# A change to a kernel

A Trainium2 kernel in Tile. Each change is traced through the code before it is run; then its result is given, and at the end why.

## The inputs

From the reference program:

~~~python
kernel_name = 'mk_adj_preln_d2_adj_512_a450c2'
def setup_inputs(seed: int = 0):
    np.random.seed(seed)
    _w = jnp.asarray
    def _rec_inputs():
        import jax
        import jax.numpy as jnp
        _gk = jax.random.key(seed)
        x = -0.0002928 + 1 * jax.random.normal(jax.random.fold_in(_gk, 1), (128, 128, 512), jnp.float32)
        _a = jax.random.bernoulli(jax.random.fold_in(_gk, 2), 0.03125, (128, 128, 128))
        _a = jnp.logical_or(_a, jnp.swapaxes(_a, -1, -2))
        _a = jnp.logical_or(_a, jnp.eye(128, dtype=bool))
        _af = _a.astype(jnp.float32)
        _af = _af * jax.random.uniform(jax.random.fold_in(_gk, 3), (128, 128, 128), jnp.float32, 0.05, 1)
        adj = _af
        _nm = jnp.ones((128, 128), dtype=bool)
        nodemask = jnp.where(_nm, 1.0, 0.0).astype(jnp.float32)
        return x, adj, nodemask
    x, adj, nodemask = _rec_inputs()
    def _L0_gnn_setup():
        import jax, jax.numpy as jnp
        import numpy as np
        B, N, DIN, DOUT, K = (4, 2048, 512, 512, 3)
        key = jax.random.key(seed)
        ks = jax.random.split(key, 8)
        X = jax.random.normal(ks[0], (B, N, DIN), dtype=jnp.float32)
        A = jax.random.uniform(ks[1], (B, N, N), dtype=jnp.float32)
        Wv = jax.random.normal(ks[2], (DIN, DOUT), dtype=jnp.float32) * 0.02
        bv = jax.random.normal(ks[3], (DOUT,), dtype=jnp.float32) * 0.02
        aw = jax.random.normal(ks[4], (2 * DOUT, 1), dtype=jnp.float32) * 0.05
        ab = jax.random.normal(ks[5], (1,), dtype=jnp.float32) * 0.05
        Wk = jax.random.normal(ks[6], (K, DIN, DOUT), dtype=jnp.float32) * 0.02
        bk = jax.random.normal(ks[7], (K, DOUT), dtype=jnp.float32) * 0.02
        return {'X': X, 'A': A, 'Wv': Wv, 'bv': bv, 'aw': aw, 'ab': ab, 'Wk': Wk, 'bk': bk}
    _L0_gnn_all = _L0_gnn_setup()
    _L0_gnn_in = {k: v for k, v in _L0_gnn_all.items() if k in ('Wv', 'bv', 'aw', 'ab', 'Wk', 'bk', )}
    del _L0_gnn_all
    def _L1_gnn_setup():
        import jax, jax.numpy as jnp
        import numpy as np
        B, N, IN_DIM, ATT_DIM = (2, 8192, 512, 512)
        key = jax.random.key(seed)
        k1, k2, k3, k4 = jax.random.split(key, 4)
        X = jax.random.normal(k1, (B, N, IN_DIM), dtype=jnp.float32)
        adj = jax.random.uniform(k2, (B, N, N), dtype=jnp.float32)
        mask = jnp.ones((B, N), dtype=jnp.float32)
        Wqk = jax.random.normal(k3, (IN_DIM, 2 * ATT_DIM), dtype=jnp.float32) / np.sqrt(IN_DIM)
        Wv = jax.random.normal(k4, (IN_DIM, IN_DIM), dtype=jnp.float32) / np.sqrt(IN_DIM)
        return {'X': X, 'adj': adj, 'mask': mask, 'Wqk': Wqk, 'Wv': Wv}
    _L1_gnn_all = _L1_gnn_setup()
    _L1_gnn_in = {k: v for k, v in _L1_gnn_all.items() if k in ('Wqk', 'Wv', )}
    del _L1_gnn_all
    return {
        "x": x,
        "adj": adj,
        "nodemask": nodemask,
        "L0_gnn_Wv": _L0_gnn_in["Wv"],
        "L0_gnn_bv": _L0_gnn_in["bv"],
        "L0_gnn_aw": _L0_gnn_in["aw"],
        "L0_gnn_ab": _L0_gnn_in["ab"],
        "L0_gnn_Wk": _L0_gnn_in["Wk"],
        "L0_gnn_bk": _L0_gnn_in["bk"],
        "L1_gnn_Wqk": _L1_gnn_in["Wqk"],
        "L1_gnn_Wv": _L1_gnn_in["Wv"],
    }
~~~

## The kernel

This version passes the check below. Parts that the changes do not touch are left out, as marked.

~~~python
from contextlib import ExitStack
from functools import partial
import concourse.bass as bass
import concourse.tile as tile
from concourse import mybir
from concourse.masks import make_identity
from concourse._compat import with_exitstack
FP = mybir.dt.float32
AF = mybir.ActivationFunctionType
OP = mybir.AluOpType
AX = mybir.AxisListType
@with_exitstack
def kernel_body(
    ctx: ExitStack,
    tc: tile.TileContext,
    x: bass.AP,
    adj: bass.AP,
    nodemask: bass.AP,
    wv0: bass.AP,
    bv0: bass.AP,
    aw: bass.AP,
    ab: bass.AP,
    wk: bass.AP,
    bk: bass.AP,
    wqk: bass.AP,
    wv1: bass.AP,
    out: bass.AP,
):
    nc = tc.nc
    B, N, D = x.shape
    K = wk.shape[0]
    P = 128
    DC = D // P
    HC = DC // 2
    HD = D // 2
    G = 2
    S32 = 32
    Q = P // S32
    NP = B // G
    EPS = 1e-5
    W2 = HD + 1
    WP = W2 + 3
    assert N == P and B <= P and B % G == 0 and D == 4 * P and K == 3
    NQ = NP // 2
    assert NP % 2 == 0
    const = ctx.enter_context(tc.tile_pool(name="const", bufs=1))
    small = ctx.enter_context(tc.tile_pool(name="small", bufs=3))
    psum = ctx.enter_context(tc.tile_pool(name="psum", bufs=1, space=bass.MemoryType.PSUM))
    dram = ctx.enter_context(tc.tile_pool(name="dram", bufs=3, space=bass.MemoryType.DRAM))
    kept = ctx.enter_context(tc.tile_pool(name="kept", bufs=1))
    layer0 = ExitStack()
    wpool = layer0.enter_context(tc.tile_pool(name="weights0", bufs=1))
    loads = layer0.enter_context(tc.tile_pool(name="loads", bufs=4))
    lefts = layer0.enter_context(tc.tile_pool(name="lefts", bufs=3))
    front = layer0.enter_context(tc.tile_pool(name="front", bufs=2))
    prep_ctx = ExitStack()
    prep = prep_ctx.enter_context(tc.tile_pool(name="prep", bufs=1, side="right"))
    setup_ctx = ExitStack()
    setup = setup_ctx.enter_context(tc.tile_pool(name="setup", bufs=1, side="right"))
    done = {}
    a1, b1, c1, e1, a2, b2, c2, e2 = (psum.tile([P, D], FP, name=n) for n in
                                      ("a1", "b1", "c1", "e1", "a2", "b2", "c2", "e2"))
    set1, set2 = (a1, b1, c1, e1), (a2, b2, c2, e2)
    def behind(what, op, *args, **how):
        with tc.issue_after(done[what]):
            return op(*args, **how)
    def ordered(op, *args, **how):
        with tc.issue_after(done["mm"]):
            done["mm"] = op(*args, **how).ins
    def bcast(ap, offset, n):
        return bass.AP(tensor=ap.tensor, offset=ap.offset + offset, ap=[[0, P], [1, n]])
    xg, ag, agb = {}, {}, {}
    def load_x(p, queue=nc.sync):
        xg[p] = loads.tile([P, G, D], FP, name="xg")
        queue.dma_start(xg[p], x[p * G:(p + 1) * G].rearrange("b n d -> n b d"))
    def load_adj(p):
        s = slice(p * G, (p + 1) * G)
        ag[p] = loads.tile([P, G, N], FP, name="ag", bufs=3)
        nc.sync.dma_start(ag[p], adj[s].rearrange("b n m -> n b m"))
        agb[p] = loads.tile([P, G, Q, S32], FP, name="agb", bufs=2)
        v = adj[s].rearrange("g (q b) (c i) -> c b (g q) i", b=S32, i=S32)
        for c in range(Q):
            nc.gpsimd.dma_start(agb[p][c * S32:(c + 1) * S32].rearrange("p g q i -> p (g q) i"), v[c])
    nc.scalar.preload_act_table_set("natural_log_exp_and_others")
    n2 = DC * 2 * W2
    w2 = kept.tile([P, n2 + 4 * HC * WP], FP, name="w2")
    r2 = w2[:, :n2].rearrange("p (c o) -> p c o", c=DC)
    t2 = w2[:, n2:].rearrange("p (t c o) -> p t c o", t=4, c=HC)[:, :, :, :W2]
    r10 = wpool.tile([P, DC, 2, D], FP, name="r10")
    t10 = wpool.tile([P, 4, HC, D], FP, name="t10")
    rl = prep.tile([P, DC, 2, D], FP, name="rl")
    tl = prep.tile([P, 4, HC, D], FP, name="tl")
    wqk_sb = tl.rearrange("p t c o -> p (t c o)").rearrange("p (c o) -> p c o", c=DC)
    wv0_sb = t10[:, :2].rearrange("p t c o -> p (t c) o")
    wqt = setup.tile([P, DC, Q, DC, S32], FP, name="wqt")
    wkt = setup.tile([P, DC, D], FP, name="wkt")
    aw_bc = setup.tile([P, 2, D], FP, name="aw_bc")
    awj = setup.tile([P, S32], FP, name="awj")
    bkj = setup.tile([P, 2, S32], FP, name="bkj")
    awt = setup.tile([P, S32], FP, name="awt")
    bkt = setup.tile([P, 2, S32], FP, name="bkt")
    nm = setup.tile([B, N], FP, name="nm")
# ... lines 103 to 112 stand in the diff
    nc.gpsimd.dma_start(nm, nodemask)
    nc.gpsimd.dma_start(bkj[:, 0], blocks32(bk, 0, Q, S32))
    nc.gpsimd.dma_start(bkj[:, 1], blocks32(bk, 2 * D, 2 * Q, D // S32))
    ident = const.tile([P, P], FP, name="ident")
    make_identity(nc, ident)
    eps = const.tile([P, 1], FP, name="eps")
    nc.vector.memset(eps, EPS)
    ones = const.tile([P, P], FP, name="ones")
    nc.vector.memset(ones, 1.0)
    bias_a = wpool.tile([P, 2, HD], FP, name="bias_a")
    bias_e = wpool.tile([P, 2, HD], FP, name="bias_e")
    nc.gpsimd.memset(bias_a[:, 0], 0.0)
    nc.gpsimd.memset(bias_e[:, 0], 0.0)
    wcols = [const.tile([P, S32], FP, name=f"wcol{i}") for i in range(3)]
    for t in wcols:
        nc.gpsimd.memset(t, 0.0)
    def rows(dst, w, chunks=range(DC), queue=nc.sync):
        for f in chunks:
# ... lines 131 to 147 stand in the diff
        done["spread"] = nc.tensor.transpose(dst, col.to_broadcast([P, P]), ident).ins
    def combine_steps(r, t):
        def step(i, a, b):
            done["right"] = nc.vector.tensor_sub(t[i], a, b).ins
        return [partial(step, 0, r[0, 1], r[0, 0]), partial(step, 1, r[1, 1], t[0]),
                partial(step, 2, r[1, 1], r[0, 1]), partial(step, 3, r[1, 0], t[1])]
    def combined(r, t):
        return dict(zip((5, 6, 7, 4, 1, 2, 3), t + [r[0, 0], r[1, 0], r[1, 1]]))
    def combine(r, t):
        for step in combine_steps(r, t):
            step()
        return combined(r, t)
    def halves(r, n):
        return {(kh, nh): r[:, kh * HC:(kh + 1) * HC, ..., nh * n:(nh + 1) * n]
                for kh in range(2) for nh in range(2)}
    def pairs(t):
        return [t[:, i].rearrange("p c (k o) -> p c k o", k=2) for i in range(4)]
    cz = const.tile([P, 1], FP, name="cz")
    maskT = const.tile([P, B], FP, name="maskT")
    wscale = const.tile([P, B], FP, name="wscale")
    def warm_whole(bank):
        with tc.issue_after(done["mm"]):
            done["mm"] = nc.tensor.matmul(bank.rearrange("p (k n) -> p k n", n=P), ones,
                                          ones[:, None, :].to_broadcast([P, D // P, P]), start=True, stop=True).ins
    def warm(times, bank, start=True):
        for _ in range(times):
            with tc.issue_after(done["mm"]) if "mm" in done else ExitStack():
                done["mm"] = nc.tensor.matmul(bank[:, :P], ones, ones, start=start, stop=True,
                                              skip_group_check=True).ins
    def over_partitions(dst, col, n):
        return nc.vector.transpose(dst.rearrange("p (j r) -> p j r", r=S32), col[:, :, None].to_broadcast([P, n, S32]))
    def attention_vector_columns():
        done["wk"] = behind("wk", nc.vector.transpose, awt, awj).ins
    def attention_vector(a):
        n = D // S32
        done["wk"] = behind("wk", over_partitions, aw_bc[:, a], awt[:, a * n:(a + 1) * n], n).ins
    def attention_columns():
        ucol = setup.tile([P, 2, DC], FP, name="ucol")
        for f in range(DC):
            for a in range(2):
                junk = front.tile([P, D], FP, name="junk", bufs=1)
                done["u"] = nc.vector.scalar_tensor_tensor(
                    junk, wv0_sb[:, f], 1.0, aw_bc[:, a, :], op0=OP.mult, op1=OP.mult, accum_out=ucol[:, a, f:f + 1]).ins
        for a in range(2):
            at = a * (W2 + HD)
            done["u"] = behind("u", nc.vector.tensor_copy, r2[:, :, at:at + 1], ucol[:, a, :, None]).ins
    ccol = small.tile([P, 2], FP, name="ccol", bufs=1)
    def constant_columns():
        for a in range(2):
            behind("right", nc.vector.scalar_tensor_tensor, awc[:, a], awc[:, a], 1.0, bvc, op0=OP.mult,
                   op1=OP.mult, accum_out=ccol[:, a:a + 1])
        done["right"] = behind("right", nc.vector.tensor_copy, c1[:, D - 1:], ab_bc).ins
    def attention_constant():
        for a in range(2):
            ordered(nc.tensor.matmul, c1[:, D - 1:], ones, ccol[:, a:a + 1], start=False, stop=(a == 1),
                    skip_group_check=True)
        nc.vector.tensor_copy(cz, c1[:, D - 1:])
    def masks():
        ordered(nc.tensor.transpose, c1[:, :B], nm, ident[:B, :B])
        nc.scalar.copy(maskT, c1[:, :B])
        nc.scalar.activation(wscale, maskT, AF.Copy, scale=float(D) ** -0.5)
    def bias_columns():
        n = HD // S32
        v = bkt[:, 0, :2 * n]
        behind("wk", nc.vector.transpose, bkt.rearrange("p s j -> p (s j)"), bkj.rearrange("p s r -> p (s r)"))
        nc.vector.tensor_add(v, v, bkt[:, 0, 2 * n:])
        nc.vector.tensor_add(v, v, bkt[:, 1, :2 * n])
        done["wk"] = nc.vector.tensor_sub(v[:, n:], v[:, n:], v[:, :n]).ins
    def bias():
# ... lines 217 to 242 stand in the diff
            st = small.tile([P, 6], FP, name="st")
            nc.vector.bn_stats(st, src[:, j, :])
            done["aggr"] = nc.vector.bn_aggr(mv[:, j, :], st).ins
        mean, var = mv[:, :, 0], mv[:, :, 1]
        r = small.tile([P, 6, G], FP, name="r")
        behind(gate, nc.scalar.activation, r[:, 0], var, AF.Ln, bias=eps)
        done["ln"] = nc.scalar.activation(r[:, 1], r[:, 0], AF.Exp, scale=-0.5).ins
        if middle:
            middle()
        behind(last if middle else "warm", nc.vector.tensor_mul, r[:, 2], r[:, 1], r[:, 1])
        nc.vector.scalar_tensor_tensor(r[:, 3], var, EPS, r[:, 2], op0=OP.add, op1=OP.mult)
        nc.vector.tensor_scalar(r[:, 4], r[:, 3], -0.5, 1.5, op0=OP.mult, op1=OP.add)
        rs = small.tile([P, 2, G], FP, name="rs")
        nc.vector.tensor_mul(rs[:, 0], r[:, 1], r[:, 4])
        done["rs"] = nc.vector.scalar_tensor_tensor(rs[:, 1], mean, -1.0, rs[:, 0], op0=OP.mult, op1=OP.mult).ins
        return rs
    def norm_relu(src, permuted=False, rs=None):
        rs = statistics(src) if rs is None else rs
        h = front.tile([P, G, D], FP, name="h")
        for j in range(G):
            to, at = h[:, j, :], src[:, j, :]
            if permuted:
                to, at = unpermuted(to), at.rearrange("p (c f a) -> p c f a", c=DC, f=Q)
            done["h"] = nc.scalar.activation(to, at, AF.Relu, bias=rs[:, 1, j:j + 1], scale=rs[:, 0, j:j + 1]).ins
        return h
    def unpermuted(h):
        return h.rearrange("p (f c a) -> p c f a", c=DC, f=Q)
    HV, LEFT, Y2, PZ, T, TT, X1, HV2, FW = ({} for _ in range(9))
    H2D, ATD, X1D = ([dram.tile(shape, FP, name=f"{name}{p}", bufs=1) for p in range(NP)]
                     for name, shape in (("h2d", [G, P, D]), ("atd", [P, G, N]), ("x1d", [G, P, D])))
    FD = [dram.tile([P, 8, G, HC, N], FP, name=f"fd{q}", bufs=1) for q in range(NQ)]
    FACTORS = (1, 5, 2, 6, 3, 7, 4)
    SLOT = {1: 0, 5: 1, 2: 2, 6: 3, 4: 5, 3: 6, 7: 7}
    L21 = 4
    def by_blocks(h, hd=None):
        hd = dram.tile([G, P, D], FP, name="hd") if hd is None else hd
        nc.sync.dma_start(hd.rearrange("g n d -> n g d"), h)
        hv = front.tile([P, G, Q, P], FP, name="hv")
        v = hd.rearrange("g (q b) (c i) -> c b (g q) i", b=S32, i=P)
        for c in range(DC):
            at = hv[c * S32:(c + 1) * S32].rearrange("p g q i -> p (g q) i")
            done["hv"] = nc.sync.dma_start(at, v[c]).ins
        return hv
    def transposed(hv, dst):
        for j in range(G):
            nc.vector.transpose(dst[:, j].rearrange("p f (n b) -> p f n b", n=Q),
                                hv[:, j].rearrange("p n (f a) -> p f n a", f=Q))
    def transposed_by_pe(h, dst, banks):
        for j in range(G):
            pt = banks[j].rearrange("p (f n) -> p f n", f=Q)
            for f in range(Q):
                ordered(nc.tensor.transpose, pt[:, f, :], h[:, j, f * P:(f + 1) * P], ident)
            (nc.vector.tensor_copy if j else nc.scalar.copy)(dst[:, j], pt)
    def left_sums(hT):
        blocks = {(j, kh): hT[:, j, kh * HC:(kh + 1) * HC].rearrange("p c n -> p (c n)")
                  for j in range(G) for kh in range(2)}
        s = lefts.tile([P, 4, HC * N], FP, name="sx")
        nc.vector.tensor_add(s[:, 0], blocks[1, 0], blocks[1, 1])
        nc.vector.tensor_sub(s[:, 1], s[:, 0], blocks[0, 0])
        nc.vector.tensor_sub(s[:, 2], blocks[0, 0], blocks[1, 0])
        done["left"] = nc.vector.tensor_sub(s[:, 3], blocks[0, 1], s[:, 1]).ins
        return dict(zip((5, 6, 7, 3, 1, 2, 4), [s[:, i] for i in range(4)] +
                        [blocks[0, 0], blocks[0, 1], blocks[1, 1]]))
    def strassen(banks, left, right, s, first, ends, steps={}, gate="warm", second="warm", seventh="warm"):
        w = right[1].shape[2:]
        a, b, c, e = (t[:, :w[0]] if len(w) == 1 else t for t in banks)
        def product(bank, i, start=False):
            if len(w) > 1:
                bank = bank.rearrange("p (k o) -> p k o", k=w[0])
            for k in range(HC):
                ordered(nc.tensor.matmul, bank, left[i][:, k * P:(k + 1) * P], right[i][:, k],
                        start=(start and k == 0), stop=(k == HC - 1), skip_group_check=True)
# ... lines 315 to 317 left out
        done["ba"] = behind(second, nc.scalar.copy, b, a).ins
        product(e, 5, first)
        done["s"] = behind(gate, nc.scalar.copy, s[:, 0], e).ins
        product(b, 6)
        done["u2"] = behind("s", nc.scalar.copy, c, b).ins
# ... lines 323 to 325 left out
        done["s7"] = behind(seventh, nc.scalar.copy, s[:, 1], c).ins
# ... lines 327 to 331 left out
    def norm0(p, rs=None):
        h = norm_relu(xg[p], rs=rs)
        HV[p] = by_blocks(h)
    def begin(p):
        hT = lefts.tile([P, G, DC, N], FP, name="x")
        transposed(HV.pop(p), hT)
        LEFT[p] = left_sums(hT)
    def for_layer1(p):
        q, second = divmod(p, 2)
        if p == 0:
            FW[0] = left.tile([P, 8, G, HC, N], FP, name="fw")
        f = FW[0]
        blocks, hv = f[:, L21:SLOT[4] + 1] if second else f[:, 0:SLOT[2] + 1:2], HV2.pop(p)
        for j in range(G):
            for k in range(2):
                done["c12"] = nc.vector.transpose(blocks[:, k, j].rearrange("p f (n b) -> p f n b", n=Q),
                                                  hv[:, j].rearrange("p n (k f a) -> p k f n a", k=2, f=HC)[:, k]).ins
# ... lines 349 to 360 left out
        at = {o: fv[:, i] for o, i in SLOT.items()}
# ... lines 362 to 365 left out
    def y2(p, steps={}, gate=None, after="ln"):
        add = partial(behind, gate, nc.vector.tensor_add) if gate else nc.vector.tensor_add
        y = Y2[p] = front.tile([P, G, 2, WP], FP, name="y2")[:, :, :, :W2]
        s = front.tile([P, 2, WP * 2], FP, name="s", bufs=1)[:, :, :W2]
        def y00(a):
            done["y00"] = behind(after if gate else "warm", nc.scalar.copy, y[:, 0, 0], a).ins
        def y10(c):
            done["y10"] = nc.scalar.copy(y[:, 1, 0], c).ins
        strassen(set2, LEFT[p], right2, s, True, {
# ... lines 375 to 378 left out
        if p > 1:
            t = small.tile([P, G, S32], FP, name="pzt", bufs=1)
            behind(gate or "warm", nc.vector.transpose, t, y[:, :, 0, :S32])
            d = dram.tile([G, Q, S32], FP, name="pzd")
            nc.gpsimd.dma_start(d.rearrange("g q b -> q g b"), t[::S32])
            PZ[p] = front.tile([P, G, N], FP, name="pz")
            done["pzq"] = nc.gpsimd.dma_start(PZ[p].rearrange("p g n -> p (g n)"), bcast(d, 0, G * N)).ins
        else:
            PZ[p] = a2[:, :G * N].rearrange("p (g n) -> p g n", g=G)
# ... lines 388 to 395 left out
    def attention_exp(p, early_work=None, gate="warm"):
        y, pz = Y2[p], PZ.pop(p)
        z = Z[p] = front.tile([P, G, N], FP, name="z", bufs=1)
        for j in range(G):
            done["pz"] = behind(gate, nc.vector.tensor_scalar, z[:, j, :], pz[:, j, :], y[:, j, 1, HD:], cz,
# ... lines 401 to 403 left out
        done["lrelu"] = behind("left" if early_work else "pz", nc.vector.scalar_tensor_tensor, z, z, 0.2, z,
                               op0=OP.mult, op1=OP.max).ins
        done["z"] = behind("warm" if gate == "warm" else "ln", nc.scalar.activation, z, z, AF.Exp).ins
# ... lines 407 to 413 left out
    def attention_t(p, gate="warm"):
        a, z = ag.pop(p), Z.pop(p)
        d = small.tile([P, 2, G], FP, name="d")
        for j in range(G):
            behind(gate, nc.vector.scalar_tensor_tensor, z[:, j, :], z[:, j, :], 1.0, a[:, j, :], op0=OP.mult,
# ... lines 419 to 426 left out
    def t_by_blocks(p):
        t, td = T.pop(p), dram.tile([G, P, N], FP, name="td")
        done["td"] = nc.sync.dma_start(td.rearrange("g n m -> n g m"), t).ins
        tv = front.tile([P, D], FP, name="junk", bufs=1)[:, :G * N].rearrange("p (g q i) -> p g q i", g=G, q=Q)
        TV[p] = tv
        v = td.rearrange("g (q b) (c i) -> c b (g q) i", b=S32, i=S32)
        for c in range(Q):
            done["tv"] = nc.sync.dma_start(tv[c * S32:(c + 1) * S32].rearrange("p g q i -> p (g q) i"), v[c]).ins
# ... lines 435 to 439 left out
    def masked(p, gate):
        aT = MASKED.pop(p)
        for j in range(G):
            b = p * G + j
            behind(gate, nc.scalar.activation, aT[:, j, :], aT[:, j, :], AF.Copy, scale=maskT[:, b:b + 1])
        nc.sync.dma_start(ATD[p], aT)
    def t_transposed(p):
        t, tt = T.pop(p), front.tile([P, G, N], FP, name="tt", bufs=1)
        pt = (a1 if p == NP - 1 else a2)[:, :G * N].rearrange("p (g n) -> p g n", g=G)
        for j in range(G):
            ordered(nc.tensor.transpose, pt[:, j, :], t[:, j, :], ident)
        nc.scalar.copy(tt, pt)
        TT[p] = tt
    def seed_a():
        nc.scalar.copy(a1, bias_a.rearrange("p k o -> p (k o)"))
    def seed_e():
        nc.scalar.copy(e1, bias_e.rearrange("p k o -> p (k o)"))
    def bias_last(bank, bias):
        part = bank[:, HD:]
        nc.vector.tensor_add(part, part, bias[:, 1])
# ... lines 460 to 464 left out
    def y10(p, steps):
        s = front.tile([P, 2, WP * 2], FP, name="s", bufs=1)[:, :, :D]
        def end12(b, t):
            done["c12"] = behind("tt" if 1 < p < NP - 1 else "rs" if p else "t", nc.vector.tensor_add, b, b, t).ins
        def end11(e, t):
            sums = p > 2 and p % 2
            if sums:
                behind("rs" if p < NP - 1 else "t", outer_left_sums)
            done["e"] = behind("sums" if sums else "rs" if p else "t", nc.vector.tensor_add, e, e, t).ins
# ... lines 474 to 478 left out
        strassen(own_set(p), LEFT.pop(p), right10, s, p == NP - 1, {
# ... lines 480 to 482 left out
            (1, 0): lambda c: None}, steps, "warm" if p else "z",
            second="h2" if 1 < p < NP - 1 else "warm")
    def inner(p):
        y = Y2.pop(p)
        z = front.tile([P, G, 2, HD], FP, name="zz", bufs=1)
        for j, nh, bank in blocks1(p):
            ordered(nc.tensor.matmul, bank[:, :HD], TT[p][:, j, :], y[:, j, nh, 1 - nh:W2 - nh], start=False,
                    stop=True, skip_group_check=True)
            nc.scalar.copy(z[:, j, nh], bank[:, :HD])
        return z
    def outer(p, z):
        tt, xs = TT.pop(p), xg.pop(p)
        hb = X1[p] = front.tile([P, G, D], FP, name="x1")
        for j, nh, bank in blocks1(p):
            ordered(nc.tensor.matmul, bank[:, HD:], tt[:, j, :], z[:, j, nh], start=False, stop=True,
                    skip_group_check=True)
        for j, nh, bank in blocks1(p):
            at = slice(nh * HD, (nh + 1) * HD)
            done["x1"] = nc.vector.scalar_tensor_tensor(hb[:, j, at], bank[:, HD:], 0.0, xs[:, j, at],
                                                        OP.max, OP.add).ins
        done["x1d"] = nc.sync.dma_start(X1D[p].rearrange("g n d -> n g d"), hb).ins
    def norm2(p):
        if p not in RS2:
            norm2_statistics(p, "s7")
        rs = RS2.pop(p)
        h = behind("s7", norm_relu, X1[p], rs=rs)
        done["h2"] = done["h"]
        if p < NP - 2:
            HV2[p] = by_blocks(h, H2D[p])
        else:
            nc.sync.dma_start(H2D[p].rearrange("g n d -> n g d"), h)
    RS2 = {}
    def norm2_statistics(p, gate="u2", middle=None):
        RS2[p] = statistics(X1[p], gate, middle)
        done["rs2"] = done["rs"]
    rightl = {}
    RWD = {o: dram.tile([P, 7, HD], FP, name=f"rwd{o}", bufs=1) for o in FACTORS}
    FIRST = 1 + 2 * DC
    LAST = FIRST + 4 * len(FACTORS)
    PIECES = [(o, slice(i, 7 if i == 5 else i + 1)) for o in FACTORS[:4] for i in range(6)]
    OUTER = ({(kh, k): rl[:, kh * HC:(kh + 1) * HC, k] for kh in range(2) for k in range(2)}, [tl[:, i] for i in range(4)])
    STAGED = {}
    def prepare(o, i, stage):
        r = {(k, h): rightl[o][:, k, h * HD:(h + 1) * HD] for k in range(2) for h in range(2)}
        if i == 0:
            STAGED[o] = stage.tile([P, 4, HD], FP, name="stage")
        t = STAGED[o]
        def store():
            behind("pzq", nc.gpsimd.dma_start, RWD[o][:, i], t[:, i])
            if i < 3:
                behind("pzq", nc.gpsimd.dma_start, RWD[o][:, 4 + i], r[((0, 0), (1, 0), (1, 1))[i]])
        return combine_steps(r, [t[:, j] for j in range(4)])[i:i + 1], store
    INNER = {5: 0, 6: 1, 7: 2, 3: 3}
    RIGHT = {5: 0, 6: 1, 7: 2, 4: 3, 1: 4, 2: 5, 3: 6}
    F, IN, H2, AT = {}, {}, {}, {}
    def put(engine, op, *args, **how):
        if engine in done:
            with tc.issue_after(done[engine]):
                done[engine] = op(*args, **how).ins
        else:
            done[engine] = op(*args, **how).ins
    def dve(op, *args, **how):
        put("dve", op, *args, **how)
    def act(op, *args, **how):
        put("act", op, *args, **how)
    def pool(op, *args, **how):
        put("pool", op, *args, **how)
    def sync(*args):
        put("sync", nc.sync.dma_start, *args)
    def swdge(*args, **how):
        put("pool", nc.gpsimd.dma_start, *args, **how)
    def load_left(q, load, halves=(0, 1)):
        if q not in F:
            F[q] = f0 if q % 2 == 0 else back[2].tile([P, 8, G, HC, N], FP, name="f")
        for i in halves:
            half = slice(SLOT[4] if i else 0, 8 if i else L21)
            load(F[q][:, half].rearrange("p o j k n -> p (o j k n)"),
                 FD[q][:, half].rearrange("p o j k n -> p (o j k n)"))
    def inner_sums(q, factors, space=None):
        first, n = min(SLOT[o] for o in factors), len(factors)
        v = F[q][:, first:first + n]
        s = early.tile([P, 4, n, N], FP, name=f"in{first}") if space is None else space.rearrange(
            "p o j k n -> p (o j k n)")[:, :4 * n * N].rearrange("p (i o n) -> p i o n", i=4, o=n)
        b = {(j, k): v[:, :, j, k] for j in range(G) for k in range(2)}
        for o in factors:
            IN[q, o] = s[:, :, SLOT[o] - first]
        return [lambda: dve(nc.vector.tensor_add, s[:, 0], b[1, 0], b[1, 1]),
# ... lines 570 to 604 stand in the diff
    constant_columns()
    with tc.issue_after(done["right"]):
        right10 = combine(halves(r10, HD), pairs(t10))
    with tc.issue_after(done["right"]), tc.issue_after(done["m"]):
        y2(0, {7: attention_constant})
        seed_a()
        seed_e()
        spread_columns(0)
        attention(0)
    with tc.issue_after(done["hv"]):
        load_x(3)
        load_adj(2)
    RS0 = {}
    for p in range(NP):
        weights, weights_end = [], None
        if DC < p <= 2 * DC:
            weights = combine_steps(*OUTER)[p - DC - 1:p - DC]
            weights_end = lambda: rightl.update(combined(*OUTER))
        elif FIRST <= p < LAST:
            o, i = divmod(p - FIRST, 4)
            weights, weights_end = prepare(FACTORS[o], i, stage)
        def between():
            if p == 0:
                RS0[2] = behind("t", statistics, xg[2])
                behind("rs", begin, 1)
                return
            if p + 2 < NP:
                behind("t", begin, p + 2)
            if p + 3 < NP:
                RS0[p + 3] = behind("left", statistics, xg[p + 3],
                                    middle=(lambda: [behind("aggr", step) for step in weights]) if weights else None, last="right")
        if p == NP - 1:
            behind("aggr", attention_t, p)
        def norms():
            at = p + 3 if p else 2
            if at < NP:
                behind("s7", norm0, at, RS0.pop(at))
        steps = {1: between, 3: norms}
        if p in T:
            steps[2] = lambda: t_transposed(p)
        if p > 1:
            steps[5] = lambda: masked(p, "ba")
        if p == NP - 1:
            steps[1] = lambda: bias_last(a2, bias_a)
            steps[5] = lambda: (bias_last(e2, bias_e), masked(p, "ba"))
        y10(p, steps)
        if 0 < p < NP - 1:
            behind("c12", for_layer1, p - 1)
        if LAST < p <= LAST + len(PIECES):
            o, i = PIECES[p - LAST - 1]
            behind("fd", nc.gpsimd.dma_start, RW[o][:, i], RWD[o][:, i])
        if p == NP - 2:
            f0 = w2[:, :8 * G * HC * N].rearrange("p (o j k n) -> p o j k n", o=8, j=G, k=HC)
            for slot in (0, SLOT[4]):
                done["c12"] = behind("c12", nc.vector.tensor_copy, f0[:, slot, 0, 0, :1],
                                     FW[0][:, SLOT[4], 1, 1, N - 1:]).ins
            load_left(0, lambda *args: behind("pzq", nc.gpsimd.dma_start, *args))
            attention_exp(p + 1, gate="c12")
            attention_adj(p + 1)
        if p == NP - 1:
            for step in inner_sums(0, FACTORS[:4]):
                behind("c12", step)
        z = inner(p)
        if p == 0:
            y2(1, {2: lambda: RS0.update({3: behind("left", statistics, xg[3], "u2")})})
# ... lines 670 to 672 left out
        behind("c12" if p else "left", outer, p, z)
        if p + 4 < NP:
            load_x(p + 4)
        if 0 < p <= DC:
            behind("x1d", rows, rl[:, :, 1], wv1, (p - 1,))
        if p == 0:
            setup_ctx.close()
            left = layer0.enter_context(tc.tile_pool(name="left", bufs=1))
            stage_ctx = ExitStack()
            stage = stage_ctx.enter_context(tc.tile_pool(name="stage", bufs=2, side="right"))
        if p + 2 < NP:
            def ahead():
                attention_exp(p + 1, gate="aggr")
# ... lines 686 to 699 left out
        if p == LAST:
# ... lines 701 to 703 left out
            RW = {o: early.tile([P, 7, HD], FP, name=f"rw{o}") for o in FACTORS[:4]}
# ... lines 705 to 711 left out
    back = [ctx.enter_context(tc.tile_pool(name=f"back{i}", bufs=1)) for i in range(4)]
    def begin_quad(q):
        S[q] = [back[0].tile([P, 2, D], FP, name=f"s{i}") for i in (1, 2)]
        C[q] = back[3 if q % 3 else 0].tile([P, 4, G, 2, HD], FP, name="c", bufs=2 if q % 3 else 1)
        W[q] = wcols[q % 3]
    def load_rest(q, load):
        H2[q] = back[2 + q % 2].tile([P, 2, G, D], FP, name="h2")
        AT[q] = back[3 * (q % 2)].tile([P, 2, G, N], FP, name="at")
# ... lines 720 to 725 left out
    for o in FACTORS[4:]:
        RW[o] = back[1].tile([P, 7, HD], FP, name=f"rw{o}")
        swdge(RW[o], RWD[o])
    load_left(1, swdge)
    F[NQ - 1] = back[3].tile([P, 8, G, HC, N], FP, name="f31")
    def load_blocks(p):
        at = F[NQ - 1][:, 6:8].rearrange("p o j k n -> p o (j k n)")
        v = H2D[p].rearrange("g (q b) (c i) -> c b (g q) i", b=S32, i=P)
        for c in range(DC):
            sync(at[c * S32:(c + 1) * S32].rearrange("p g (q i) -> p (g q) i", q=Q), v[c])
        return at.rearrange("p g (q i) -> p g q i", q=Q)
    def block_transposes(second, hv):
        f = F[NQ - 1]
        blocks = f[:, L21:SLOT[4] + 1] if second else f[:, 0:SLOT[2] + 1:2]
        def one(k, j):
            dve(nc.vector.transpose, blocks[:, k, j].rearrange("p f (n b) -> p f n b", n=Q),
                hv[:, j].rearrange("p n (k f a) -> p k f n a", k=2, f=HC)[:, k])
# ... lines 743 to 745 left out
        at = {o: fv[:, i] for o, i in SLOT.items()}
# ... lines 747 to 750 left out
    def copy(to, at):
        act(nc.scalar.copy, to, at)
    def one_round(q, banks, factors, s, ends, direct=False, early=None):
        n = len(factors)
        a, b, c, e = (t[:, :n * HD] for t in banks)
        s = s[:, :, :n * HD]
        v = [t.rearrange("p (s d) -> p s d", s=n) for t in (a, b, c, e)]
        sv = s.rearrange("p k (s d) -> p k s d", s=n)
        def product(bank, i, start=False):
            for at, o in enumerate(factors):
                ordered(nc.tensor.matmul, bank[:, at * HD:(at + 1) * HD], left1(q, o, i), RW[o][:, RIGHT[i]],
                        start=start and at == 0, stop=True, skip_group_check=True)
        def p1():
            product(a, 1, True)
            copy(b, a)
        def p5():
# ... lines 767 to 769 left out
            else:
                copy(s[:, 0], e)
        def p6():
            product(b, 6)
            copy(c, b)
# ... lines 775 to 777 left out
        def p7():
# ... lines 779 to 783 left out
            else:
                copy(s[:, 1], c)
# ... lines 786 to 796 left out
    def plain_ends(to):
        return {(0, 0): lambda a: copy(to(0, 0), a),
                (1, 1): lambda e, t: dve(nc.vector.tensor_add, to(1, 1), e, t),
                (0, 1): lambda b, t: dve(nc.vector.tensor_add, to(0, 1), b, t),
                (1, 0): lambda c: copy(to(1, 0), c)}
    def adding_ends(to, other, last=False):
# ... lines 803 to 813 left out
    def together(first, second, work={}):
        for i, steps in enumerate(zip(first, second)):
# ... lines 816 to 819 left out
    def peaks(w, pw, at=0):
# ... lines 821 to 837 left out
        at = 3 * 2 * G + pair * G + j
        act(nc.scalar.activation, v, v, AF.Copy, scale=W[q][:, at:at + 1])
    def spread_scores(col):
        t = small.tile([P, S32], FP, name="pwt", bufs=1)
        dve(nc.vector.transpose, t, col)
        d = dram.tile([S32, Q, S32], FP, name="pwd")
        sync(d.rearrange("g q b -> q g b"), t)
        dst = back[3].tile([P, 2 * G, N], FP, name="pw")
        sync(dst.rearrange("p g n -> p (g n)"), bcast(d, 0, 2 * G * N))
        return dst
    def scores(q, pair, y):
        for j in range(G):
            junk = back[0].tile([P, D], FP, name="junk")
# ... lines 851 to 862 left out
    def aggregate(q):
        AGG[q] = back[0].tile([P, 2, G, D], FP, name="agg")
        for i, bank in enumerate((a1, a2, e1, e2)):
            pair, j = divmod(i, 2)
            ordered(nc.tensor.matmul, bank, AT[q][:, pair, j], H2[q][:, pair, j], start=True, stop=True)
            copy(AGG[q][:, pair, j], bank)
# ... lines 869 to 879 left out
    def last_block(q):
        behind = IN[q + 1, LATE[0]][:, 3, :1] if q + 2 < NQ else W[q][:, 2 * G - 1:2 * G]
        pool(nc.gpsimd.tensor_copy, gate, behind)
# ... lines 883 to 891 left out
    gate = small.tile([P, 1], FP, name="gate", bufs=1)
    sums = inner_sums(0, LATE)
    for q in range(NQ - 1):
# ... lines 895 to 906 left out
        together(one_round(q, set1, (1, 5), s1, plain_ends(lambda i, j: c[:, 0:2, i, j])),
                 one_round(q, set2, (2, 6), s2, adding_ends(
                     lambda i, j: c[:, 2:4, i, j],
                     lambda i, j: c[:, 0:1, i, j].to_broadcast([P, 2, HD]))),
# ... lines 911 to 943 left out
        if q == NQ - 2:
            del hooks[5], hooks[6]
            sums = inner_sums(NQ - 1, LATE, back[2].tile([P, 8, G, HC, N], FP, name="f"))
# ... lines 947 to 960 left out
    x1 = back[2].tile([P, 2, G, D], FP, name="h2")
# ... lines 962 to 970 left out
    def first_copied(i, j):
        def end(bank):
            copy(c_(0, i, j), bank[:, 0])
# ... lines 974 to 990 left out
    def second_p5():
        t = s2[:, 0].rearrange("p (k d) -> p k d", k=2)
        pool(nc.gpsimd.tensor_add, c[:, 1, :, 1], c[:, 0, :, 1], t[:, 0:1].to_broadcast([P, G, HD]))
        pool(nc.gpsimd.tensor_add, c[:, 3, :, 1], c[:, 1, :, 1], t[:, 1:2].to_broadcast([P, G, HD]))
# ... lines 995 to 998 left out
    def a_h2(g):
        pair, j = divmod(g, 2)
        bank = (a2, e2, b2, c2)[g]
        ordered(nc.tensor.matmul, bank, AT[q][:, pair, j], H2[q][:, pair, j], start=True, stop=True)
        if pair:
            copy(AGG[q][:, j], bank)
    def spread_columns_of(w, bank, at, n):
        spread = bank[:, :n * N] if n > G else bank[:, HD:]
        spread = spread.rearrange("p (g n) -> p g n", g=n)
        for j in range(n):
            ordered(nc.tensor.transpose, spread[:, j], w[:, at + j:at + j + 1].to_broadcast([P, P]), ident)
        return peaks(w, spread, at)
    AGG[q] = back[0].tile([P, G, D], FP, name="agg")
    def score(pair, j, y):
        junk = back[0].tile([P, D], FP, name="junk")
        b, at = (2 * q + pair) * G + j, pair * G + j
        dve(nc.vector.scalar_tensor_tensor, junk, AGG[q][:, j] if pair else (a2, e2)[j], wscale[:, b:b + 1],
# ... lines 1016 to 1029 left out
    soft[2] = spread_columns_of(W[prior], e1, 0, 2 * G)
# ... lines 1031 to 1043 left out
    soft[0] = spread_columns_of(W[q], a1, 0, G)
# ... lines 1045 to 1060 left out
    def both(i, j):
        to = c[:, 1::2, i, j]
        return lambda bank, *t: dve(nc.vector.tensor_add, to, bank.to_broadcast([P, 2, HD]), to)
    def p5_of_r5(k):
        pool(nc.gpsimd.tensor_add, c[:, k, :, 1], c[:, k, :, 1], s1[:, 0:1, :HD].to_broadcast([P, G, HD]))
    corners = ((0, 0), (1, 1), (0, 1), (1, 0))
    r4 = one_round(q, set1, (4,), s1, {at: on_s7(*at) for at in corners},
                   early=lambda e: in_place(c[:, 0, :, 1])(e.to_broadcast([P, G, HD])))
    r5 = one_round(q, set2, (5,), s1, {at: both(*at) for at in corners}, direct=True)
    def seeded(i, j):
        return lambda bank, *t: ordered(nc.tensor.matmul, bank[:, 0], ident, c_(1, i, j), start=False, stop=True,
                                        skip_group_check=True)
    r3 = one_round(q, set1, (3,), s1, {(0, 0): seeded(0, 0), (0, 1): seeded(0, 1), (1, 0): seeded(1, 0),
                                       (1, 1): lambda bank: in_place(c_(1, 1, 1))(bank[:, 0])},
                   early=lambda e: in_place(c[:, 1, :, 1])(e.to_broadcast([P, G, HD])))
    def finish(pair, j, queue, *halves):
        r, at = x1[:, pair, j], 3 * 2 * G + pair * G + j
        for half, v in halves or [(slice(0, D), c[:, 2 * pair + 1, j].rearrange("p h d -> p (h d)"))]:
# ... lines 1079 to 1095 left out
    lower, upper = slice(0, HD), slice(HD, D)
    steps((r5, 3), (r3, 0), (r5, 4), (r3, 1), (r5, 5))
    soft[1] = spread_columns_of(W[q], e2, G, G)
# ... lines 1099 to 1105 left out
    finish(0, 0, nc.scalar, (lower, a1[:, :HD]), (upper, b1[:, :HD]))
# ... lines 1107 to 1109 left out
    finish(0, 1, nc.sync, (upper, c_(1, 1, 1)), (lower, c1[:, :HD]))
_INS = ['x', 'adj', 'nodemask', 'L0_gnn_Wv', 'L0_gnn_bv', 'L0_gnn_aw', 'L0_gnn_ab', 'L0_gnn_Wk',
        'L0_gnn_bk', 'L1_gnn_Wqk', 'L1_gnn_Wv']
def kernel(**inputs):
# ... lines 1114 to 1120 left out
    for name in _INS:
        a = _np.ascontiguousarray(inputs[name])
        arrays[f"in_{name}_dram"] = a
        args.append(nc.dram_tensor(f"in_{name}_dram", a.shape, _mybir.dt.from_np(a.dtype), kind="ExternalInput").ap())
    args.append(nc.dram_tensor("out_0_dram", inputs['x'].shape, _mybir.dt.float32, kind="ExternalOutput").ap())
# ... lines 1126 to 1129 left out
~~~

## The check

Each version is built for the chip and then run in the instruction-level simulator with its race detector on. The run must end, and the outputs must be finite and agree with the reference within bounds. A version can fail by a data race, a semaphore race, a deadlock, NaN or inf, wrong values, a read of memory that it has not written, or a refusal by the build. The simulator fills memory that was never written with NaN and refuses most reads of bytes that still belong to an earlier tile. Tile gives a tile its slot at its first write; tiles of one tag take their slots in the order in which the code first writes them, while other ready work may be reordered; a deadlock over slots is found when the kernel is built.

## Change 1, to the kernel above

~~~diff
--- before.py
+++ after.py
@@ -103,10 +103,14 @@
     ab_bc = setup.tile([P, 1], FP, name="ab_bc")
     awc = setup.tile([P, 2, DC], FP, name="awc")
     bvc = setup.tile([P, DC], FP, name="bvc")
+    for oh in range(2):
+        for ch in range(2):
+            part = [bass.AP(tensor=wqk.tensor, offset=wqk.offset + (ch * HC + c) * P * 2 * D + oh * HD,
+                            ap=[[2 * D, P], [D, 2], [1, HD]]) for c in range(HC)]
+            for c in range(HC):
+                nc.sync.dma_start(wqk_sb[:, ch * HC + c].rearrange("p (a o) -> p a o", a=2)[:, :, oh * HD:(oh + 1) * HD],
+                                  part[c])
     load_x(0)
-    for c in range(DC):
-        nc.sync.dma_start(wqk_sb[:, c], wqk[c * P:(c + 1) * P])
-    load_x(1)
     def blocks32(ap, offset, times, n):
         return bass.AP(tensor=ap.tensor, offset=ap.offset + offset, ap=[[0, times], [S32, n], [1, S32]])
     nc.scalar.dma_start(awj, blocks32(aw, 0, Q, S32))
@@ -131,17 +135,19 @@
             queue.dma_start(dst[:, f], bass.AP(tensor=w.tensor, offset=w.offset + f * S32 * D,
                                                ap=[[P * D, DC], [D, S32], [1, D]]))
     gate = setup.tile([P, 1], FP, name="gate")
-    done["gate"] = nc.gpsimd.tensor_copy(gate, wqk_sb[:, 2, :1]).ins
     weights0 = [(wv0_sb, wv0), (r2[:, :, 1:1 + D], wk[2])] + [(r10[:, :, k], wk[1 - k]) for k in range(2)]
+    for dst, w in weights0[:2]:
+        rows(dst, w)
+        if dst is wv0_sb:
+            load_x(1)
+    done["gate"] = nc.gpsimd.tensor_copy(gate, wv0_sb[:, DC - 1, :1]).ins
     with tc.issue_after(done["gate"]):
-        for dst, w in weights0[:2]:
+        for dst, w in weights0[2:]:
             rows(dst, w, range(HC, DC), nc.gpsimd)
         nc.gpsimd.dma_start(bvc, bv0.rearrange("(p c) -> p c", c=DC))
         nc.gpsimd.dma_start(awc, aw.rearrange("(a p c) o -> p a (c o)", a=2, c=DC))
         nc.gpsimd.dma_start(ab_bc, bcast(ab, 0, 1))
-        for dst, w in weights0[2:]:
-            rows(dst, w, range(HC, DC), nc.gpsimd)
-    for dst, w in weights0:
+    for dst, w in weights0[2:]:
         rows(dst, w, range(HC))
     load_x(2)
     def spread(dst, col):
@@ -217,26 +223,31 @@
         n = HD // S32
         for i, to in enumerate((bias_a, bias_e)):
             behind("wk", over_partitions, to[:, 1], bkt[:, 0, i * n:(i + 1) * n], n)
-    def weights_transposed(chunks):
-        banks = [a2, e2, a1, b1, c1, e1]
-        for c in chunks:
-            for a in range(2):
-                bank = banks[(c * 2 + a) % len(banks)]
-                pt = bank.rearrange("p (o i) -> p o i", o=DC)
-                for o in range(DC):
-                    at = a * D + o * P
-                    ordered(nc.tensor.transpose, pt[:, o, :], wqk_sb[:, c, at:at + P], ident)
-                if a:
-                    done["wk"] = behind("wq" if c == HC else "wk", nc.scalar.copy if c == HC else nc.vector.tensor_copy, wkt[:, :, c * P:(c + 1) * P], pt).ins
-                else:
-                    done["wq"] = behind("wq", nc.scalar.copy, wqt[:, :, :, c, :], pt.rearrange("p o (f a) -> p o f a", f=Q)).ins
-    def score_matrix(f):
+    def weights_transposed(ch, oh, banks):
+        for a, bank in enumerate(banks):
+            pt = bank.rearrange("p (k n) -> p k n", n=P)
+            for c in range(HC):
+                for o in range(HC):
+                    at = a * D + (oh * HC + o) * P
+                    ordered(nc.tensor.transpose, pt[:, o * HC + c if a else c * HC + o, :],
+                            wqk_sb[:, ch * HC + c, at:at + P], ident)
+            if a:
+                done["wk"] = behind("wk", nc.vector.tensor_copy,
+                                    wkt[:, oh * HC:(oh + 1) * HC, ch * HD:(ch + 1) * HD],
+                                    bank.rearrange("p (o n) -> p o n", o=HC)).ins
+            else:
+                done["wq"] = behind("wq", nc.scalar.copy,
+                                    wqt[:, oh * HC:(oh + 1) * HC].rearrange("p o f c a -> p (o f) c a")[
+                                        :, :, ch * HC:(ch + 1) * HC],
+                                    bank.rearrange("p (c o a) -> p o c a", c=HC, a=S32)).ins
+    def score_matrix(f, oh):
         bank = set1[f]
-        for o in range(DC):
+        for o in range(oh * HC, (oh + 1) * HC):
             ordered(nc.tensor.matmul, bank, wqt[:, o, f].rearrange("p c a -> p (c a)"), wkt[:, o],
-                    start=(o == 0), stop=(o == DC - 1))
+                    start=(o == 0), stop=(o == DC - 1), skip_group_check=True)
         done["m"] = done["mm"]
-        nc.scalar.copy(rl[:, f, 0], bank)
+        if oh:
+            done["wq"] = behind("wq", nc.scalar.copy, rl[:, f, 0], bank).ins
     def statistics(src, gate="warm", middle=None, last="aT"):
         mv = small.tile([P, G, 2], FP, name="mv")
         for j in range(G):
@@ -570,35 +581,37 @@
                 lambda: dve(nc.vector.tensor_sub, s[:, 1], s[:, 0], b[0, 0]),
                 lambda: dve(nc.vector.tensor_sub, s[:, 2], b[0, 0], b[1, 0]),
                 lambda: dve(nc.vector.tensor_sub, s[:, 3], b[0, 1], s[:, 1])]
-    warm(7, e2)
+    warm(1, e2)
     warm_whole(b2)
-    done["warm"] = done["mm"]
+    warm_whole(c2)
+    done["warm"] = done["wk"] = done["wq"] = done["mm"]
+    weights_transposed(0, 0, (a2, e2))
+    weights_transposed(1, 0, (c1, e1))
+    attention_vector_columns()
+    attention_vector(0)
+    weights_transposed(0, 1, (a2, e2))
+    attention_vector(1)
+    score_matrix(0, 0)
+    masks()
+    score_matrix(1, 0)
+    weights_transposed(1, 1, (a2, e2))
     h0_rs = statistics(xg[0])
-    done["wk"], done["wq"] = done["rs"], done["ln"]
-    weights_transposed(range(1))
+    score_matrix(2, 0)
+    score_matrix(3, 0)
     h0 = behind("wq", norm_relu, xg[0], True, h0_rs)
     done["wq"] = done["h"]
-    attention_vector_columns()
-    attention_vector(0)
-    warm_whole(c2)
-    weights_transposed(range(1, 2))
-    attention_vector(1)
-    bias_columns()
-    warm(2, b2, False)
-    weights_transposed(range(2, 3))
-    warm(2, b2, False)
-    weights_transposed(range(3, 4))
+    score_matrix(0, 1)
     hT0 = lefts.tile([P, G, DC, N], FP, name="x")
-    transposed_by_pe(h0, hT0, (a1, b1))
-    masks()
+    transposed_by_pe(h0, hT0, (a2, e2))
+    behind("wk", attention_columns)
+    LEFT[0] = behind("u", left_sums, hT0)
+    behind("left", bias_columns)
     bias()
     rs1 = behind("wk", statistics, xg[1], "wq")
-    LEFT[0] = left_sums(hT0)
-    behind("left", attention_columns)
     for p in range(2):
         load_adj(p)
-    for f in range(Q):
-        score_matrix(f)
+    for f in range(1, Q):
+        score_matrix(f, 1)
     behind("wq", norm0, 1, rs1)
     with tc.issue_after(done["u"]):
         right2 = combine(halves(r2, W2), [t2[:, i] for i in range(4)])
~~~

### Trace

1. The hunks in order.
 - Load hunk: the four `wqk_sb` chunk loads become eight loads on `nc.sync` (views of `tl`). `load_x(0)` moves after them and `load_x(1)` moves away.
 - Rows hunk: `wv0_sb` and `r2` get all chunks on sync, with `load_x(1)` between. `gate` reads `wv0_sb`, and only `r10` keeps the gpsimd half.
 - Function hunk: `weights_transposed(ch, oh, banks)` fills `wqt` and `wkt` by quarter. `score_matrix(f, oh)` splits its accumulation in two over `set1[f]`.
 - Driver hunk: fewer warm matmuls, earlier `c2` warm, reordered calls. `transposed_by_pe` uses `a2, e2`; `masks`, `bias_columns` and `attention_columns` move.

2. Do the eight loads cover `wqk_sb` exactly? `tl` holds 4·2·512 = 4096 elements per partition, so `c=DC` gives chunks of 1024 = 2D. For ch=0, oh=0, c=0 the source offset is 0 with steps `[2 * D, P], [D, 2], [1, HD]`, that is columns 0–255 and 512–767 of rows 0–127. The destination `(a o)` with a=2 takes `[:, :, 0:256]`, the same columns. For ch=1, oh=1, c=1 the offset is 3·128·1024 + 256, giving columns 256–511 and 768–1023 of rows 384–511, placed in chunk 3 at the same columns. Four chunks times two halves cover all 1024 columns, and source and destination shapes are both [128, 2, 256].

3. Are all the other weights still loaded? `rows(dst, w)` defaults to `range(DC)` on sync, so `wv0_sb` and `r2[:, :, 1:1 + D]` get chunks 0–3. For `r10`, `weights0[2:]` gets chunks 2–3 on gpsimd and 0–1 on sync. All sixteen loads are present. `bvc`, `awc` and `ab_bc` remain. `load_x` is still called 0, 1, 2 in order, so the `xg` tag (four slots) keeps its order.

4. Can the new gate form a cycle? `nc.gpsimd.tensor_copy(gate, wv0_sb[:, DC - 1, :1])` waits for the last `wv0` load, which is issued on sync behind only loads that need no compute result. The `nm` and `bkj` DMAs, the identity and the memsets are issued on gpsimd before it. The read is after its writer in the code and both operands are SBUF, legal on gpsimd. Nothing in the wait leads back to gpsimd.

5. Does the transposed layout of Wq agree? For a=0, slot c·2+o holds the block of chunk ch·2+c and output block oh·2+o; its 128 columns are (f, a) with 4·32. The evacuation reads `bank.rearrange("p (c o a) -> p o c a", c=HC, a=S32)`, inferring o = 512/64 = 8, which is (o, f). The destination merges o (step 512) and f (step 128, count 4), which is contiguous, giving [128, 8, 4, 32]; slicing c to two gives [128, 8, 2, 32], equal to the source. The removed code put element (f, a) of block o, chunk c at `wqt[:, o, f, c, a]`; the new one does likewise.

6. Does Wk agree? For a=1 the slot is o·2+c, so `p (o n)` with o=2 has n=256 = (c, 128). It goes to `wkt[:, oh*2+o, ch*256 + c*128 + n]`, where the removed code put it. Calls (0,0), (1,0), (0,1), (1,1) fill all quarters.

7. Is every quarter written before its matmul? `score_matrix(f, 0)` reads o = 0, 1 with all four chunks: calls (0,0) and (1,0) both precede it. `score_matrix(0, 1)` reads o = 2, 3: calls (0,1) and (1,1) precede it. The RAW dependencies are derived from tile accesses.

8. Does splitting the accumulation lose the partial sum? The Trainium skill (PSUM page) says a first matmul clears written bits over its whole bank, and one without the flag adds where the bit is set.
 - a1: opened by `score_matrix(0, 0)`; afterwards only a2, e2, c1, b1, e1 receive writes until `score_matrix(0, 1)`.
 - b1: opened by `score_matrix(1, 0)`; nothing else names b1 until f=1, oh=1.
 - c1: transposed weights, then `masks()` writes `c1[:, :B]`, then `score_matrix(2, 0)` opens it. The mask copy precedes the opening write in code, so it is a tracked WAR.
 - e1: transposed weights read by DVE, then opened by `score_matrix(3, 0)`.
 The moved `transposed_by_pe(h0, hT0, (a2, e2))` no longer touches a1 or b1. Each half has start only at o=0, stop only at o=3, `skip_group_check=True`, and the copy to `rl` occurs only `if oh`. The additions run in o order as before, so the partial survives.

9. Do later unstarted products still find set bits? `strassen` writes b by a copy and runs `product(b, 6)` with no start. For set2, b2 and c2 were covered over 512 columns by `warm_whole`, and no new transpose uses either bank; a2 and e2 end in transposes. `product(e, 5, first)` starts e2 in `y2(0)`; the opening lines that handle a2 are omitted, but the earlier code likewise left a2 last written by transposes. For set1 the last writers before `seed_a` and `seed_e` are full-width score matmuls, so every bit of a1, b1, c1, e1 is set, including `c1[:, D - 1:]` for `attention_constant`. The removed `warm(2, b2, False)` only added to contents that get overwritten by the copy.

10. Do the ordering names exist, and can they loop? `done["wk"]` and `done["wq"]` start as the warm matmul, a PE instruction; `issue_after` then adds edges only for instructions on PE, so the first ACT and DVE copies get none. The copies carry real data dependencies. `done["u"]` is set inside `attention_columns`, then `left_sums` runs behind it and sets `done["left"]`, then `bias_columns` sets `done["wk"]` used by `bias`. Each edge goes back to an earlier-traced instruction.

11. Do slots deadlock? `rs`, `r`, `mv` are created in the order h0, x1 as before, `x` first for `hT0`, `h` for h0 then `norm0(1)`. The eight `junk` tiles with one buffer have no later reader. No slot is awaited from an instruction behind its successor, and no tile is added.

12. Are moved reads written? `attention_columns` reads `aw_bc` after `attention_vector(0)` and `(1)`, and all four `wv0_sb` chunks. It writes r2 columns 0 and 513, beside the loads at 1–512. `masks` reads `nm` and `ident`, both produced earlier on gpsimd. `bias_columns` reads `bkj` and precedes `bias()`, which precedes both seeds. `constant_columns` overwrites c1's last column after the copy of c1 to `rl`, a tracked WAR.

13. Can PE and a reader meet in a bank? a2 and e2 are reused by successive transposes while ACT reads a2 and DVE reads e2. The bank rule of the skill forbids overlap in one bank, and each tile occupies its own bank with cross-engine accesses serialized by generated waits. That closes the collision question.

14. The balance: layouts, loads and name order agree. The riskiest new access is the unstarted second half into c1 after `masks`; `start=(o == 0)` in `score_matrix(2, 0)`, issued after the mask transpose, closes it. The remaining doubt lies in omitted lines and scheduling. The forecast is that the check is met.

Verdict before the run: it passes the check (chance of passing: 88 in 100).

### Result

The version passed the check.

## Why change 1 passed

A near version read memory that it had not written, or went out of bounds:

~~~text
RuntimeError: Attempt to read data for sbuf tensor t10_98 (id: 8) accessed memory that's uninitialized
~~~

From that version to this one:

~~~diff
--- before.py
+++ after.py
@@ -136,5 +136,4 @@
                                                ap=[[P * D, DC], [D, S32], [1, D]]))
     gate = setup.tile([P, 1], FP, name="gate")
-    done["gate"] = nc.gpsimd.tensor_copy(gate, wv0_sb[:, DC - 1, :1]).ins
     weights0 = [(wv0_sb, wv0), (r2[:, :, 1:1 + D], wk[2])] + [(r10[:, :, k], wk[1 - k]) for k in range(2)]
     for dst, w in weights0[:2]:
@@ -142,4 +141,5 @@
         if dst is wv0_sb:
             load_x(1)
+    done["gate"] = nc.gpsimd.tensor_copy(gate, wv0_sb[:, DC - 1, :1]).ins
     with tc.issue_after(done["gate"]):
         for dst, w in weights0[2:]:
~~~

The place where the change could most easily have broken is the `gate` copy, whose source moved from `wqk_sb` to `wv0_sb`. `wv0_sb` is a view of `t10[:, :2]`, and its only printed first writer is `rows(dst, w)` on the first pass of the loop over `weights0[:2]`. `gate` reads the first element of chunk `DC - 1`, so it must be traced after those loads. The version has it after the loop, so the copy depends on the load of chunk 3.

The near version traced the copy before the loop. No writer then existed to wait for, and Tile takes dependencies from the access history in traced order; the later load would wait for the read instead. Its message names the tensor, `t10_98`, as uninitialized. The message does not name the instruction, but the two versions differ only in where that line stands.

In the kernel before the change, `gate` read `wqk_sb[:, 2, :1]` after the loads of all chunks, which protected it. The rule is that a read must be traced after its writer: the dependency part follows from how Tile tracks accesses, the refusal from the message.

The split score matmuls hold because `start=(o == 0)` opens each bank once, the halves run in order, and no printed write reaches a bank between its two halves.

The trace in hindsight. The forecast was right. The deciding step is 4: "The read is after its writer in the code" is what the near version's message confirms. The conclusion of that step held, but its sentence that puts "the memsets" on gpsimd is too wide: those of `eps` and `ones` are `nc.vector.memset`. Step 9 calls the score matmuls the last writers of set1 before the seeds; in c1's last column `constant_columns` writes after them, a DVE copy that changes no written bits, so its conclusion stands. Recounted: eight `wqk` loads, sixteen weight loads, `r2` columns 0 and 513 beside loads at 1 to 512. Step 14 ranks the second half into c1 as riskiest; the near version broke at `gate`, which step 4 had closed. Steps 4 and 12 place the identity on gpsimd, though the body of `make_identity` is not printed, so that is a guess. Step 9 leaves the opening of a2 to omitted lines. The pass shows that neither did harm in the simulator, not which engine builds the identity; the chip is not run.

To carry over. When loads are reordered and a small copy used only for ordering gets a new source, check that the copy is traced after the load that first writes that source, following the view to its base tile.
